# A change to a kernel

A Trainium2 kernel in raw Bass. Each change is traced through the code before it is run; then its result is given, and at the end why.

## The inputs

From the reference program:

~~~python
kernel_name = 'mk_prb_d2_jaxref_r4_2d0a06'
~~~

The reference program's inputs, by name, type and shape:

~~~text
L0_attn_seq_embeddings: float32 [8, 1024, 256]
L0_attn_in_proj_w: float32 [1024, 256]
L0_attn_conv_w: float32 [512, 1, 4]
L0_attn_conv_b: float32 [512]
L0_attn_x_proj_w: float32 [96, 512]
L0_attn_dt_proj_w: float32 [512, 64]
L0_attn_dt_proj_b: float32 [512]
L0_attn_A_log: float32 [512, 16]
L0_attn_D: float32 [512]
L0_attn_out_proj_w: float32 [256, 512]
L0_attn_ffn_w1: float32 [1024, 256]
L0_attn_ffn_b1: float32 [1024]
L0_attn_ffn_w2: float32 [256, 1024]
L0_attn_ffn_b2: float32 [256]
L0_ffn_scores: float32 [1024, 8]
L0_ffn_expert_weights: float32 [1024, 2]
L0_ffn_top_experts: int32 [1024, 2]
L0_ffn_w1: float32 [256, 2048]
L0_ffn_w2: float32 [2048, 256]
L1_attn_qkv_w: float32 [256, 768]
L1_attn_qkv_b: float32 [768]
L1_attn_w1_write: float32 [256, 64]
L1_attn_w2_write: float32 [256, 64]
L1_attn_w1_read: float32 [256, 64]
L1_attn_w2_read: float32 [256, 64]
L1_attn_memv_w: float32 [256, 256]
L1_attn_memv_b: float32 [256]
L1_attn_memg_w: float32 [256, 16]
L1_attn_memg_b: float32 [16]
L1_attn_mem_scale: float32 [16]
L1_attn_out_w: float32 [256, 256]
L1_attn_out_b: float32 [256]
L1_attn_J: float32 [6, 6]
L1_attn_decays: float32 [16]
L1_ffn_W1: float32 [1024, 256]
L1_ffn_b1: float32 [1024]
L1_ffn_W2: float32 [256, 1024]
L1_ffn_b2: float32 [256]
L1_ffn_scale: float32 []
~~~

## The kernel

This version passes the check below. Parts that the changes do not touch are left out, as marked.

~~~python
from contextlib import ExitStack
import concourse.bass as bass
from concourse import mybir
F32 = mybir.dt.float32
F32R = mybir.dt.float32r
BF16 = mybir.dt.bfloat16
ALU = mybir.AluOpType
ACT = mybir.ActivationFunctionType
AX_X = mybir.AxisListType.X
P = 128
B, S, D = 8, 1024, 256
NT = S // P
KD = D // P
HALF = 512
NC = S // HALF
TC = HALF // P
DI, NS, DTR, NCONV = 512, 16, 64, 4
MI = DI // P
FF = 1024
MF = FF // P
ME = 2048 // P
H, DH, NG = 16, 16, 8
VC = 2 * (DH + 1)
VW = 64
SLOTS = 4
NPQ = 21
FCH = 3
FR = 7 * H
EPS = 1e-5
CAP = 30.0
LN_UNITS = [("xt", c, k) for c in range(NC) for k in range(KD)]
WEIGHTS = [("in", KD * 2 * DI), ("xproj", MI * (DTR + 2 * NS)), ("dt", DI), ("oproj", MI * D), ("f1", KD * FF),
           ("f2", MF * D), ("qk", KD * 2 * D), ("ta", KD * 464), ("tb", KD * 320), ("out", KD * D),
           ("g1", KD * FF), ("g2", MF * D)]
PARAMS = [("convw", MI * NCONV), ("convb", MI), ("dtb", MI), ("alog", MI * NS), ("dskip", MI), ("fb1", MF),
          ("qkb", 4), ("gb1", MF), ("scale", 1), ("decay", 1), ("fb2", D), ("vb", D), ("mvb", D), ("mgb", H),
          ("mscale", H), ("outb", D), ("gb2", D), ("jdiag", 6 * H), ("ident", P), ("mask", P), ("maskt", P),
          ("sumpq", FCH * H), ("sel", VC), ("pick", 2 * NS), ("mean", P), ("ew", 2 * NT)]
def columns(layout):
    at, out = 0, {}
    for name, n in layout:
        out[name] = (at, at + n)
        at += n
    return out, at
W_AT, W_COLS = columns(WEIGHTS)
P_AT, P_COLS = columns(PARAMS)
def ring_plan(units):
    plan, owner, count = {}, {}, {"a": 0, "v": 0}
    for n, (name, banks, drainers) in enumerate(units):
        need = {"a": 0, "v": 0}
        for bank in banks:
            for who, k in owner.get(bank, {}).items():
                need[who] = max(need[who], k)
        for who in drainers:
            count[who] += 1
        for bank in banks:
            owner[bank] = {who: count[who] for who in drainers}
        assert name not in plan
        plan[name] = (banks, n + 1, need, dict(owner[banks[0]]))
    return plan
def narrow(names, start=0):
    return [(name, [4 + (start + i) % 4], who) for i, (name, who) in enumerate(names)]
# ... lines 63 to 80 left out
def layer1_names():
# ... lines 82 to 86 left out
    for ch in range(FCH):
        for c in range(NC):
            out += [(("fw", ch, c), "v"), (("fr", ch, c), "v")]
    out += [(("ms",), "v")]
    out += [(("qk", g, s, c), "av") for g in range(2) for s in range(2) for c in range(NC)]
    return out
def attention_events():
    ev = []
    def maxima(g):
        return [("sm", 2 * g + p, it) for p in range(2) for it in range(NT)]
    def exps(g):
        return [("st", 2 * g + p, jt) for p in range(2) for jt in range(NT)]
    for g in (0, 1):
        ev += maxima(g) + [("mt", g)]
    for g in range(NG):
        st, sm = exps(g), maxima(g + 2) if g + 2 < NG else []
        for i in range(len(st)):
            ev.append(st[i])
            if sm:
                ev.append(sm[i])
        if sm:
            ev.append(("mt", g + 2))
    out, late, turn = [], [], []
    for e in ev + [None] * (PV_LAG + TURN_LAG):
        if e:
            out.append(e)
        if e is None or e[0] == "st":
            if e:
                late.append(("pv",) + e[1:])
            if turn and turn[0][0] == 0:
                out.append(("ot", turn.pop(0)[1]))
            turn = [(n - 1, g) for n, g in turn]
            if late and (e is None or len(late) > PV_LAG):
                pv = late.pop(0)
                out.append(pv)
                if pv[1] % 2 == 1 and pv[2] == NT - 1:
                    turn.append((TURN_LAG - 1, pv[1] // 2))
    return out
PV_LAG = 2
TURN_LAG = 2
EVENTS = attention_events()
EXPS = [e for e in EVENTS if e[0] == "st"]
PT_RING = 3
LO_POOL = (4, 5, 6, 7)
WIDE = [[4, 5], [6, 7], [0, 1]]
# ... lines 132 to 142 left out
MOE_PLAN = ring_plan(narrow(moe_names()))
# ... lines 144 to 147 left out
ROW_PLAN = ring_plan(_units)
def lo_count(u, who):
    return sum(1 for e in EXPS[:u] if (e[2] in LO_POOL) == (who == "p"))
def build(nc, x_in, w_in, p_in, moe1_in, moe2_in, resid, out):
    ctx = ExitStack()
    with ctx:
        def sb(name, shape, dt=F32, where=ctx):
            return where.enter_context(nc.sbuf_tensor(name, shape, dt))
        def sem(name):
            return ctx.enter_context(nc.semaphore(name))
        w_all = sb("w_all", [P, W_COLS])
        p_all = sb("p_all", [P, P_COLS])
        x_row = sb("x_row", [P, NT, D])
        xT = sb("xT", [P, KD, S + 1])
        neg_a = sb("neg_a", [P, MI * NS])
# ... lines 163 to 174 left out
        def weight(name, k=None):
            a, b = W_AT[name]
            v = w_all[:, a:b]
            return v if k is None else v.rearrange("p (k n) -> p k n", k=k)
        def param(name):
            a, b = P_AT[name]
            return p_all[:, a:b]
# ... lines 182 to 185 left out
        def place(at, *buffers):
            views = []
            for name, shape, *dt in buffers:
                views.append(nc.alloc_sbuf_tensor_at(name, shape, dt[0] if dt else F32, offset=at))
                n = 4
                for extent in shape[1:]:
                    n *= extent
                at += -(-n // 32) * 32
            assert at <= arena_end, (at, arena_end)
            return views + [at]
        moe1, moe2, moe_xn, moe_h, _ = place(
            arena_at, ("moe1", [P, KD, ME * P]), ("moe2", [P, ME, D]), ("moe_xn", [P, NT, D]),
            ("moe_h", [P, 3, HALF]))
        (mix, raw, xm, delta, du, gate, dt_low, bc_parts, b_wide, decay, state, carry, mT, h0, _) = place(
# ... lines 200 to 204 left out
        (vals, z, rows, rden, seq, smax, body_at) = place(
            arena_at, ("vals", [P, NT * H * VC + VW], F32R), ("z", [P, NT, D]), ("rows", [P, 2, S], F32R),
            ("rden", [P, NT, 2]), ("seq", [P, NT, 2, DH]), ("smax", [P, NT, H]))
# ... lines 208 to 217 left out
            ("feat_r", [P, NT, NPQ * H]), ("gsum", [FR, 2, S + 1]), ("prod", [P, FCH, S]),
            ("gate_in", [P, NT, H]), ("mem_in", [P, NT, H]), ("gate8", [P, NT]))
        v_sum = feat_r[:, :, 0:D]
        qs, ks, parts_at = place(body_at, ("qs", [P, SLOTS, S], F32R), ("ks", [P, SLOTS, S], F32R))
        *parts1, pt_at = place(parts_at, *[(f"part1{i}", [P, S], F32R) for i in range(4)])
        exps, exps_hi, oT, _ = place(pt_at, ("exps", [P, PT_RING, S]), ("exps_hi", [P, PT_RING, S], F32R),
                                     ("oT", [P, S]))
        exps_lo, _ = place(pt_at, ("exps_lo", [P, PT_RING, S], F32R))
        *parts0, _ = place(pt_at, *[(f"part0{i}", [P, S], F32R) for i in range(4)])
        parts = [parts0, parts1]
        zT, g1, g2, h1, done, _ = place(
            body_at, ("zT", [P, KD, S]), ("g1", [P, KD, FF]), ("g2", [P, MF, D]), ("h1", [P, 3, HALF]),
            ("done", [P, NT // 2, 2, D]))
        ps = ctx.enter_context(nc.psum_tensor("ps", [P, 8, 512], F32))
# ... lines 232 to 234 left out
        def acc_tile(tt):
            return ps[:, tt // 2, (tt % 2) * D:(tt % 2 + 1) * D]
        params_in = sem("params_in")
        weights_in = sem("weights_in")
        moe_in = sem("moe_in")
        setup_v = sem("setup_v")
        setup_a = sem("setup_a")
        setup_p = sem("setup_p")
# ... lines 243 to 245 left out
        x_loaded = sem("x_loaded")
        chain_v = sem("chain_v")
        chain_a = sem("chain_a")
        chain_p = sem("chain_p")
        ring_filled = sem("ring_filled")
        drained_a = sem("drained_a")
        drained_v = sem("drained_v")
# ... lines 253 to 282 left out
        lines_sqrt = sem("lines_sqrt")
        lines_done = sem("lines_done")
        feat_w_done = sem("feat_w_done")
        feat_r_done = sem("feat_r_done")
        sig_done = sem("sig_done")
        ks_ones = sem("ks_ones")
        pt_read = sem("pt_read")
        exps_hi_done = sem("exps_hi_done")
        exps_lo_v = sem("exps_lo_v")
# ... lines 292 to 300 left out
        q_in = [sem(f"q_in{g}") for g in range(NG)]
        k_in = [sem(f"k_in{g}") for g in range(NG)]
        neg_in = [sem(f"neg_in{g}") for g in range(NG)]
        per_round = [
            x_loaded, chain_v, chain_a, chain_p, ring_filled, drained_a,
            drained_v, ln_var, ln_sqrt, xn_done, resid_in, pad_zero,
            tap_done, conv_done, silu_done, gate_done, bc_hi, dt_done,
            dl_clamped, dl_log, du_done, skip_done, decay_done, driven,
            scanned, weighed, state_read, y_gated, h_read, acc_read,
            row_sum, l1_clear, rows_in, outer_done, lines_read, lines_sq,
            lines_sqrt, lines_done, feat_w_done, feat_r_done, sig_done, ks_ones,
            pt_read, exps_hi_done, exps_lo_v, exps_lo_p, v_summed, vals_hi,
            vals_done, oT_done, seq_done, z_done, out_sum, out_left] + q_in + k_in + neg_in
        def claim(plan, unit):
            banks, _, need, _ = plan[unit]
            if need["a"]:
                nc.tensor.wait_ge(drained_a, need["a"])
            if need["v"]:
                nc.tensor.wait_ge(drained_v, need["v"])
            return ps[:, banks[0]:banks[-1] + 1, :].rearrange("p b n -> p (b n)")
        def full(eng, plan, unit):
            banks, ready, _, _ = plan[unit]
            eng.wait_ge(ring_filled, ready)
            return ps[:, banks[0]:banks[-1] + 1, :].rearrange("p b n -> p (b n)")
        def drained(eng, plan, unit, who):
            eng.wait_ge(drained_a if who == "a" else drained_v, plan[unit][3][who])
        chain = {"v": 0, "a": 0, "p": 0}
        def link(who, ins):
            chain[who] += 1
            signal = {"v": chain_v, "a": chain_a, "p": chain_p}[who]
            ins.then_inc(signal, 1)
            {"v": nc.vector, "a": nc.scalar, "p": nc.gpsimd}[who].wait_ge(signal, chain[who])
        def end_round(eng, n, leader=False):
            chain.update(v=0, a=0, p=0)
            eng.sem_inc(round_done, 1)
            if leader:
                eng.wait_ge(round_done, 5)
                for one in per_round + [round_done]:
                    eng.sem_clear(one)
                eng.sem_inc(round_go, 1)
            else:
                eng.wait_ge(round_go, n)
                eng.sem_inc(round_seen, 1)
        def wide(ap, middle):
            return ap.unsqueeze(1).broadcast_to([ap.shape[0], middle, ap.shape[1]])
        def tokens(t, n=P, shift=1):
            return slice(shift + t * P, shift + t * P + n)
        def products(eng, dst, c6):
            by_q = dst[:, :, :].rearrange("p t (q h) -> p t q h", h=H)
            at = 0
            for p in range(6):
                n = 6 - p
                last = eng.tensor_tensor(by_q[:, :, at:at + n, :],
                                         c6[:, :, :, p].unsqueeze(2).broadcast_to([P, NT, n, H]),
                                         c6[:, :, :, p:6].rearrange("p t h q -> p t q h"), ALU.mult)
                at += n
            return last
        block = ctx.enter_context(nc.Block())
        @block.sync
        def _(sp):
            sp.dma_start(p_all[:, :], p_in).then_inc(params_in, 16)
            sp.dma_start(x_row[:, :, :], x_in[0].rearrange("(t p) d -> p t d", p=P)).then_inc(x_loaded, 16)
            sp.dma_start(moe1[:, :, :], moe1_in).then_inc(moe_in, 16)
            sp.dma_start(moe2[:, :, :], moe2_in).then_inc(moe_in, 16)
            sp.dma_start(w_all[:, :], w_in).then_inc(weights_in, 16)
            sp.dma_start(resid[1:B], x_in[1:B]).then_inc(resid_out, 16)
            sp.wait_ge(x_loaded, 16)
            sp.wait_ge(acc_read, 2 * NC)
            sp.dma_start(resid[0].rearrange("(t p) d -> p t d", p=P), x_row[:, :, :]).then_inc(resid_out, 16)
            sp.wait_ge(resid_out, 32)
            end_round(sp, 1, leader=True)
            with sp.Fori(0, B) as b:
# ... lines 373 to 378 left out
                for r in range(8):
                    sp.dma_start(even[r:r + 1, (r % 4) * D:(r % 4 + 1) * D], xn1[1 + 2 * r:2 + 2 * r, 0, :])\
                      .then_inc(rows_in, 16)
                sp.dma_start(odd, xn1[2:18:2, 0, :]).then_inc(rows_in, 16)
                sp.dma_start(odd_hi[4:8, :], xn1[10:18:2, 0, :]).then_inc(rows_in, 16)
                sp.wait_ge(ks_ones, 1)
                def stack(g):
                    group = g // 4
                    q_hi, q_lo, k_hi, k_lo = parts[group]
                    for i in range(2):
                        for who in "av":
                            drained(sp, ROW_PLAN, ("qk", group, i, 1), who)
                    if g >= SLOTS:
                        full(sp, ROW_PLAN, ("st", 2 * (g - SLOTS) + 1, NT - 1))
                    for hi, lo, dst, signal, order in ((q_hi, q_lo, qs, q_in, "hhl"), (k_hi, k_lo, ks, k_in, "hlh")):
                        for half in range(2):
                            j = 2 * (g % 4) + half
                            for r, part in enumerate(order):
                                src = hi if part == "h" else lo
                                row = 64 * half + DH * r
                                sp.dma_start(dst[row:row + DH, g % SLOTS, :].bitcast(F32),
                                             src[DH * j:DH * (j + 1), :].bitcast(F32)).then_inc(signal[g], 16)
# ... lines 401 to 416 left out
                for i in range(NT // 2):
                    sp.wait_ge(out_sum, i + 1)
                    sp.dma_start(
                        out[bass.ds(b, 1), 2 * i * P:(2 * i + 2) * P, :].rearrange("a (t p) d -> p (a t) d", p=P),
                        done[:, i, :, :]).then_inc(out_left, 16)
                sp.wait_ge(out_left, 16 * (NT // 2))
                end_round(sp, b + 2, leader=True)
        @block.tensor
        def _(pe):
            mm, tp = nc.tensor.matmul, nc.tensor.transpose
            def normalised_T(plan, prefix, xn, base):
                for unit in LN_UNITS:
                    _, c, k = unit
# ... lines 430 to 434 left out
            def mlp(plan, tag, c, n_hidden, up, src, down, hidden, base, fresh):
                for m in range(n_hidden + 1):
                    if m < n_hidden:
                        bank = claim(plan, (tag, c, m))
                        for k in range(KD):
                            last = mm(bank, up[:, k, m * P:(m + 1) * P], src[k], start=(k == 0), stop=(k == KD - 1))
                        last.then_inc(ring_filled, 1)
                    if m >= 1:
                        j = m - 1
                        drained(pe, plan, (tag, c, j), "a")
                        for tt in range(TC):
                            last = mm(acc_tile(tt), hidden[:, (base + j) % 3, tt * P:(tt + 1) * P], down[:, j, :],
                                      start=(fresh and j == 0 and tt % 2 == 0), stop=(j == n_hidden - 1),
                                      skip_group_check=True)
                        last.then_inc(h_read, 1)
# ... lines 450 to 455 left out
                    pe.wait_ge(acc_read, 2 * c)
                mlp(MOE_PLAN, "h", c, ME, moe1, [xT[:, k, tokens(TC * c, HALF)] for k in range(KD)], moe2, moe_h,
                    ME * c, True)
            pe.wait_ge(weights_in, 16)
            pe.wait_ge(setup_a, 6)
            pe.wait_ge(setup_v, 3)
            end_round(pe, 1)
            def layer0(c):
# ... lines 464 to 532 left out
                    for k in range(KD):
                        mm(acc_tile(tt)[:, k * P:(k + 1) * P], mT[:, k, tt * P:(tt + 1) * P], ident,
                           is_transpose=True, start=(tt % 2 == 0 and k == 0), stop=False, skip_group_check=True)
                mlp(plan, "h", c, MF, weight("f1", KD), [mT[:, k, :] for k in range(KD)], weight("f2", MF), h0,
                    MF * c, False)
            def attention():
                plan = ROW_PLAN
                u = 0
                for e in EVENTS:
                    kind, h = e[0], e[1]
                    g, base = h // 2, 64 * (h % 2)
                    if kind == "sm":
                        it = e[2]
                        both = claim(plan, e)
                        if it == 0 and h % 2 == 0:
                            pe.wait_ge(q_in[g], 96)
                            pe.wait_ge(k_in[g], 96)
                        width = (it + 1) * P
                        for at in range(0, width, HALF):
                            n = min(HALF, width - at)
                            mm(both[:, at:at + n], qs[base:base + 48, g % SLOTS, it * P:(it + 1) * P],
                               ks[base:base + 48, g % SLOTS, at:at + n], start=True, stop=(at + n < width),
                               skip_group_check=True)
                        mm(both[:, it * P:width], ident_b[:, :], mask_b[:, 0, :], start=False, stop=True,
                           skip_group_check=True).then_inc(ring_filled, 1)
                    elif kind == "mt":
                        g = e[1]
# ... lines 560 to 564 left out
                    elif kind == "st":
# ... lines 566 to 569 left out
                        width = (NT - jt) * P
                        for at in range(0, width, HALF):
                            n = min(HALF, width - at)
                            mm(both[:, at:at + n], ks[base:base + 50, g % SLOTS, jt * P:(jt + 1) * P],
                               qs[base:base + 50, g % SLOTS, jt * P + at:jt * P + at + n], start=True, stop=(at > 0),
                               skip_group_check=True)
                        mm(both[:, 0:P], ident_b[:, :], mask_b[:, 1, :], start=False, stop=True,
                           skip_group_check=True).then_inc(ring_filled, 1)
                    elif kind == "pv":
                        jt = e[2]
# ... lines 580 to 609 left out
            def layer1():
# ... lines 611 to 644 left out
                for ch in range(FCH):
                    for c in range(NC):
                        for name, feat in (("fw", feat_w), ("fr", feat_r)):
                            bank = claim(plan, (name, ch, c))
                            for tt in range(TC):
                                last = tp(bank[0:FR, tt * P:(tt + 1) * P],
                                          feat[:, TC * c + tt, ch * FR:(ch + 1) * FR], ident)
                            last.then_inc(ring_filled, 1)
                bank = claim(plan, ("ms",))
                drained(pe, plan, ("fr", FCH - 1, NC - 1), "v")
                pick = param("sumpq").rearrange("p (c h) -> p c h", c=FCH)
                for t in range(NT):
                    for ch in range(FCH):
                        last = mm(bank[:, t * H:(t + 1) * H], prod[0:FR, ch, t * P:(t + 1) * P], pick[0:FR, ch, :],
                                  start=(ch == 0), stop=(ch == FCH - 1))
                last.then_inc(ring_filled, 1)
                w = weight("qk", KD)
                for g in range(2):
                    for i in range(2):
                        for c in range(NC):
                            bank = claim(plan, ("qk", g, i, c))
                            for k in range(KD):
                                last = mm(bank, w[:, k, i * D + g * P:i * D + (g + 1) * P],
                                          xT[:, k, tokens(TC * c, HALF)], start=(k == 0), stop=(k == KD - 1))
                            last.then_inc(ring_filled, 1)
                attention()
                for c in range(NC):
                    for k in range(KD):
# ... lines 673 to 718 left out
        def _(act):
            def f(out_, in_, func, **kw):
                return nc.scalar.activation(out_, in_, func, **kw)
# ... lines 722 to 801 left out
            def attention():
                plan = ROW_PLAN
                u = 0
                for e in EVENTS:
                    if e[0] == "mt":
                        g = e[1]
                        both = full(act, plan, e)
                        if g:
                            act.wait_ge(neg_in[g - 1], 32)
                        f(neg_hi, both[0:2, :], ACT.Copy, scale=-1.0).then_inc(drained_a, 1)
                    elif e[0] == "st":
                        h, jt = e[1], e[2]
                        both = full(act, plan, e)
                        if u == 0:
                            for slot in range(SLOTS):
                                act.wait_ge(q_in[slot], 96)
                                act.wait_ge(k_in[slot], 96)
                        if u >= PT_RING:
                            act.wait_ge(pt_read, u - PT_RING + 1)
                        width = (NT - jt) * P
                        f(exps[:, u % PT_RING, 0:width], both[:, 0:width], ACT.Exp,
                          scale=float(DH) ** -0.5).then_inc(drained_a, 1)
                        drained(act, plan, e, "a")
                        f(exps_hi[:, u % PT_RING, 0:width], exps[:, u % PT_RING, 0:width], ACT.Copy)\
                            .then_inc(exps_hi_done, 1)
                        u += 1
            def layer1():
# ... lines 829 to 842 left out
                for c in range(NC):
                    bank = full(act, plan, ("jw", c))
                    f(jlines[:, TC * c:TC * (c + 1), :, :].rearrange("p t h j -> p (t h j)"), bank[:, 0:TC * 6 * H],
                      ACT.Copy).then_inc(drained_a, 1)
                drained(act, plan, ("ms",), "v")
                f(mem_in[:, :, :], mem_in[:, :, :], ACT.Sigmoid).then_inc(sig_done, 1)
                f(gate_in[:, :, :], gate_in[:, :, :], ACT.Sigmoid).then_inc(sig_done, 1)
                act.wait_ge(ks_ones, 1)
                for g in range(2):
                    for i, hi in enumerate((parts[g][0], parts[g][2])):
                        for c in range(NC):
                            bank = full(act, plan, ("qk", g, i, c))
                            f(hi[:, c * HALF:(c + 1) * HALF], bank, ACT.Identity,
                              bias=param("qkb")[:, 2 * i + g:2 * i + g + 1]).then_inc(drained_a, 1)
                attention()
                for c in range(NC):
                    for k in range(KD):
                        bank = full(act, plan, ("zt", k, c))
                        f(zT[:, k, c * HALF:(c + 1) * HALF], bank, ACT.Copy).then_inc(drained_a, 1)
                for c in range(NC):
                    hidden(plan, "g", c, MF, ACT.Gelu, param("gb1"), h1, MF * (NC + c))
# ... lines 864 to 873 left out
        def _(dve):
            V = nc.vector
            def normalise(x, xn, n):
                for t in range(NT):
                    last = V.bn_stats(ln_stats[:, t, :], x[:, t, :])
                link("v", last)
                for t in range(NT):
                    last = V.bn_aggr(ln_mv[:, t, :], ln_stats[:, t, :])
                link("v", last)
                V.tensor_scalar(ln_std[:, :], ln_mv[:, :, 1], EPS, None, ALU.add).then_inc(ln_var, 1)
                dve.wait_ge(ln_sqrt, n)
                link("v", V.reciprocal(ln_rstd[:, :], ln_std[:, :]))
                for t in range(NT):
                    V.tensor_scalar(xn[:, t, :], x[:, t, :], ln_mv[:, t, 0:1], ln_rstd[:, t:t + 1], ALU.subtract,
                                    ALU.mult).then_inc(xn_done, 1)
# ... lines 889 to 990 left out
                                           ALU.subtract)
                    at += 3 - i
                last.then_inc(lines_read, 1)
            def memory():
                plan = ROW_PLAN
                V.memset(gsum[:, :, 0:1], 0.0)
                for t in range(NT):
                    bank = full(dve, plan, ("pa", t))
                    drained(dve, plan, ("pa", t), "a")
                    V.tensor_tensor(v_sum[:, t, :], bank[:, 0:D], param("vb"), ALU.add).then_inc(v_summed, 1)
                    V.tensor_tensor(gate_in[:, t, :], bank[:, 448:464], param("mgb"), ALU.add)\
                        .then_inc(drained_v, 1)
                    bank = full(dve, plan, ("pb", t))
                    drained(dve, plan, ("pb", t), "a")
                    V.tensor_tensor(z[:, t, :], bank[:, 0:D], param("mvb"), ALU.add).then_inc(drained_v, 1)
                    if t >= 1:
                        line_coordinates(t - 1)
                line_coordinates(NT - 1)
                dve.wait_ge(lines_read, NT)
                square = feat_w[:, :, 0:2 * H * 6].rearrange("p t (h j) -> p t h j", j=6)
                flat = "p t h j -> p (t h) j"
                link("v", V.tensor_tensor(square, lines[:, :, :, :], lines[:, :, :, :], ALU.mult))
                V.tensor_reduce(norm[:, :].rearrange("p (t h) -> p t h", t=NT), square, AX_X, ALU.add)\
                    .then_inc(lines_sq, 1)
                dve.wait_ge(lines_sqrt, 1)
                link("v", V.tensor_scalar(norm[:, :], norm[:, :], 1e-12, None, ALU.max))
                link("v", V.reciprocal(norm[:, :], norm[:, :]))
                V.tensor_tensor(lines[:, :, :, :].rearrange(flat), lines[:, :, :, :].rearrange(flat),
                                norm[:, :].unsqueeze(2).broadcast_to([P, NT * 2 * H, 6]), ALU.mult)\
                    .then_inc(lines_done, 1)
                drained(dve, plan, ("jw", NC - 1), "a")
                products(V, feat_w, jlines[:, :, :, :]).then_inc(feat_w_done, 1)
                rate = param("decay")[0:FR, :]
                for ch in range(FCH):
                    for c in range(NC):
                        bank = full(dve, plan, ("fw", ch, c))
                        g = gsum[:, ch % 2]
                        V.tensor_tensor_scan(g[:, 1 + c * HALF:1 + (c + 1) * HALF],
                                             rate.broadcast_to([FR, HALF]), bank[0:FR, :],
                                             g[:, HALF:HALF + 1] if c else 0.0, ALU.mult, ALU.add)\
                            .then_inc(drained_v, 1)
                        drained(dve, plan, ("fw", ch, c), "v")
                        bank = full(dve, plan, ("fr", ch, c))
                        V.scalar_tensor_tensor(prod[0:FR, ch, c * HALF:(c + 1) * HALF], g[:, c * HALF:(c + 1) * HALF],
                                               rate, bank[0:FR, :], ALU.mult, ALU.mult).then_inc(drained_v, 1)
                bank = full(dve, plan, ("ms",))
                V.tensor_tensor(mem_in[:, :, :], bank[:, 0:NT * H].rearrange("p (t h) -> p t h", t=NT),
                                wide(param("mscale"), NT), ALU.mult).then_inc(drained_v, 1)
                dve.wait_ge(sig_done, 2)
                link("v", V.tensor_tensor(mem_in[:, :, :], mem_in[:, :, :], gate_in[:, :, :], ALU.mult))
                link("v", V.tensor_reduce(gate8[:, :], mem_in[:, :, :], AX_X, ALU.add))
                link("v", V.tensor_scalar(gate8[:, :], gate8[:, :], 1.0 / H, None, ALU.mult))
                for t in range(NT):
                    last = V.tensor_scalar(z[:, t, :], z[:, t, :], gate8[:, t:t + 1], None, ALU.mult)
                link("v", last)
            def attention():
                plan = ROW_PLAN
                u = 0
                for e in EVENTS:
                    kind = e[0]
                    if kind == "sm":
                        h, it = e[1], e[2]
                        both = full(dve, plan, e)
                        V.tensor_reduce(smax[:, it, h:h + 1], both[:, 0:(it + 1) * P], AX_X, ALU.max)\
                            .then_inc(drained_v, 1)
                    elif kind == "mt":
                        drained(dve, plan, e, "a")
                        V.scalar_tensor_tensor(neg_lo, full(dve, plan, e)[0:2, :], -1.0,
                                               neg_hi.bitcast(F32), ALU.mult, ALU.subtract)\
                            .then_inc(drained_v, 1)
                    elif kind == "pv":
                        h, jt = e[1], e[2]
                        if jt not in LO_POOL:
                            dve.wait_ge(exps_hi_done, u + 1)
                            at = (slice(None), u % PT_RING, slice(0, (NT - jt) * P))
                            V.tensor_tensor(exps_lo[at], exps[at],
                                            exps_hi[at].bitcast(F32), ALU.subtract)\
                                .then_inc(exps_lo_v, 1)
                        u += 1
                        if jt in (TC - 1, NT - 1):
                            half = slice(0, HALF) if jt < TC else slice(HALF, S)
                            dve.wait_ge(pt_read, u)
                            if h >= 2 and h % 2 == 0 and jt < TC:
                                full(dve, plan, ("ot", h // 2 - 1))
                            V.tensor_copy(oT[VW * (h % 2):VW * (h % 2 + 1), half], pv_acc[:, half])\
                                .then_inc(oT_done, 1)
                    elif kind == "ot":
                        g = e[1]
                        bank = full(dve, plan, e)[:, 0:NT * VC].rearrange("p (t h d) -> p t h d", t=NT, h=2)
                        link("v", V.reciprocal(rden[:, :, :], bank[:, :, :, DH]))
                        V.tensor_tensor(seq[:, :, :, :], bank[:, :, :, 0:DH],
                                        rden[:, :, :].unsqueeze(3).broadcast_to([P, NT, 2, DH]), ALU.mult)\
                            .then_inc(drained_v, 1)
                        drained(dve, plan, e, "v")
                        part = z[:, :, g * 2 * DH:(g + 1) * 2 * DH]
                        last = V.tensor_tensor(part, part, seq[:, :, :, :].rearrange("p t h d -> p t (h d)"), ALU.add)
                last.then_inc(z_done, 1)
            def layer1():
                plan = ROW_PLAN
                normalise(x_row, xn1, 3)
                memory()
                for g in range(2):
                    for i, (hi, lo) in enumerate((parts[g][0:2], parts[g][2:4])):
                        for c in range(NC):
                            bank = full(dve, plan, ("qk", g, i, c))
                            drained(dve, plan, ("qk", g, i, c), "a")
                            half = slice(c * HALF, (c + 1) * HALF)
                            V.scalar_tensor_tensor(lo[:, half], bank, param("qkb")[:, 2 * i + g:2 * i + g + 1],
                                                   hi[:, half].bitcast(F32), ALU.add, ALU.subtract)\
                                .then_inc(drained_v, 1)
                attention()
                scale = param("scale")
                w1, w2 = weight("g1", KD), weight("g2", MF)
# ... lines 1104 to 1132 left out
        def _(pool):
            G = nc.gpsimd
# ... lines 1135 to 1153 left out
            def layer1():
                plan = ROW_PLAN
                pool.wait_ge(xn_done, NT + 1)
                G.memset(odd_hi, 0.0)
                G.memset(even, 0.0).then_inc(l1_clear, 1)
                G.memset(vals_by_head[:, :, :, 0, DH].bitcast(F32), 1.0)
                G.memset(vals_by_head[:, :, :, 1, DH].bitcast(F32), 0.0)
# ... lines 1161 to 1174 left out
                G.tensor_tensor(vals_by_head[:, :, :, 1, 0:DH], by_head,
                                vals_by_head[:, :, :, 0, 0:DH].bitcast(F32), ALU.subtract).then_inc(vals_done, 1)
                pool.wait_ge(vals_done, 1)
                pool.wait_ge(lines_done, 1)
                products(G, feat_r, lines[:, :, H:2 * H, :]).then_inc(feat_r_done, 1)
                pool.wait_ge(rows_in, 160)
                drained(pool, plan, ("ms",), "v")
                G.memset(ks[:, :, :].bitcast(F32), 1.0).then_inc(ks_ones, 1)
                for u, (_, _, jt) in enumerate(EXPS):
                    if jt in LO_POOL:
                        pool.wait_ge(exps_hi_done, u + 1)
                        at = (slice(None), u % PT_RING, slice(0, (NT - jt) * P))
                        G.tensor_tensor(exps_lo[at], exps[at],
# ... lines 1188 to 1199 left out
def kernel(**inputs):
# ... lines 1201 to 1263 left out
    args = [nc.dram_tensor(k, v.shape, mybir.dt.from_np(v.dtype), kind="ExternalInput").ap()
            for k, v in arrays.items()]
    resid = nc.dram_tensor("resid", (B, S, D), F32, kind="Internal").ap()
    out = nc.dram_tensor("out", (B, S, D), F32, kind="ExternalOutput").ap()
# ... lines 1268 to 1270 left out
~~~

## The check

Each version is built for the chip and then run in the instruction-level simulator with its race detector on. The run must end, and the outputs must be finite and agree with the reference within bounds. A version can fail by a data race, a semaphore race, a deadlock, NaN or inf, wrong values, a read of memory that it has not written, or a refusal by the build. The simulator fills memory that was never written with NaN and refuses most reads of bytes that still belong to an earlier tile.

## Change 1, to the kernel above

~~~diff
--- before.py
+++ after.py
@@ -29,9 +29,8 @@
 EPS = 1e-5
 CAP = 30.0
 LN_UNITS = [("xt", c, k) for c in range(NC) for k in range(KD)]
-WEIGHTS = [("in", KD * 2 * DI), ("xproj", MI * (DTR + 2 * NS)), ("dt", DI), ("oproj", MI * D), ("f1", KD * FF),
-           ("f2", MF * D), ("qk", KD * 2 * D), ("ta", KD * 464), ("tb", KD * 320), ("out", KD * D),
-           ("g1", KD * FF), ("g2", MF * D)]
+WEIGHTS = [("in", KD * 2 * DI), ("xproj", MI * (DTR + 2 * NS)), ("dt", DI), ("oproj", MI * D), ("qk", KD * 2 * D), ("ta", KD * 464), ("tb", KD * 320), ("out", KD * D),
+           ("g1", KD * FF), ("g2", MF * D), ("f1", KD * FF), ("f2", MF * D)]
 PARAMS = [("convw", MI * NCONV), ("convb", MI), ("dtb", MI), ("alog", MI * NS), ("dskip", MI), ("fb1", MF),
           ("qkb", 4), ("gb1", MF), ("scale", 1), ("decay", 1), ("fb2", D), ("vb", D), ("mvb", D), ("mgb", H),
           ("mscale", H), ("outb", D), ("gb2", D), ("jdiag", 6 * H), ("ident", P), ("mask", P), ("maskt", P),
@@ -42,7 +41,8 @@
         out[name] = (at, at + n)
         at += n
     return out, at
-W_AT, W_COLS = columns(WEIGHTS)
+W_AT, W_ALL_COLS = columns(WEIGHTS)
+W_COLS = W_AT["f1"][0]
 P_AT, P_COLS = columns(PARAMS)
 def ring_plan(units):
     plan, owner, count = {}, {}, {"a": 0, "v": 0}
@@ -87,9 +87,9 @@
     for ch in range(FCH):
         for c in range(NC):
             out += [(("fw", ch, c), "v"), (("fr", ch, c), "v")]
+    out += [(("qk", 0, i, c), "av") for i in range(2) for c in range(NC)]
     out += [(("ms",), "v")]
-    out += [(("qk", g, s, c), "av") for g in range(2) for s in range(2) for c in range(NC)]
-    return out
+    return out + [(("qk", 1, i, c), "av") for i in range(2) for c in range(NC)]
 def attention_events():
     ev = []
     def maxima(g):
@@ -156,6 +156,8 @@
         def sem(name):
             return ctx.enter_context(nc.semaphore(name))
         w_all = sb("w_all", [P, W_COLS])
+        mlp0_at = -(-nc.sbuf_base // 32) * 32
+        sb("mlp0_place", [P, W_ALL_COLS - W_COLS + 8])
         p_all = sb("p_all", [P, P_COLS])
         x_row = sb("x_row", [P, NT, D])
         xT = sb("xT", [P, KD, S + 1])
@@ -193,6 +195,10 @@
                 at += -(-n // 32) * 32
             assert at <= arena_end, (at, arena_end)
             return views + [at]
+        w_mlp0, = place(mlp0_at, ("w_mlp0", [P, W_ALL_COLS - W_COLS]))[:-1]
+        k_odd, = place(mlp0_at, ("k_odd", [P, SLOTS, S], F32R))[:-1]
+        w_up0 = w_mlp0[:, 0:KD * FF].rearrange("p (k n) -> p k n", k=KD)
+        w_down0 = w_mlp0[:, KD * FF:].rearrange("p (k n) -> p k n", k=MF)
         moe1, moe2, moe_xn, moe_h, _ = place(
             arena_at, ("moe1", [P, KD, ME * P]), ("moe2", [P, ME, D]), ("moe_xn", [P, NT, D]),
             ("moe_h", [P, 3, HALF]))
@@ -218,10 +224,11 @@
             ("feat_r", [P, NT, NPQ * H]), ("gsum", [FR, 2, S + 1]), ("prod", [P, FCH, S]),
             ("gate_in", [P, NT, H]), ("mem_in", [P, NT, H]), ("gate8", [P, NT]))
         v_sum = feat_r[:, :, 0:D]
-        qs, ks, parts_at = place(body_at, ("qs", [P, SLOTS, S], F32R), ("ks", [P, SLOTS, S], F32R))
-        *parts1, pt_at = place(parts_at, *[(f"part1{i}", [P, S], F32R) for i in range(4)])
-        exps, exps_hi, oT, _ = place(pt_at, ("exps", [P, PT_RING, S]), ("exps_hi", [P, PT_RING, S], F32R),
-                                     ("oT", [P, S]))
+        qs, k_even, pt_at = place(body_at, ("qs", [P, SLOTS, S], F32R), ("k_even", [P, SLOTS, S], F32R))
+        exps, exps_hi, *parts1, oT, _ = place(
+            pt_at, ("exps", [P, PT_RING, S]), ("exps_hi", [P, PT_RING, S], F32R),
+            *[(f"part1{i}", [P, S], F32R) for i in range(4)], ("oT", [P, S]))
+        ks = [k_even, k_odd]
         exps_lo, _ = place(pt_at, ("exps_lo", [P, PT_RING, S], F32R))
         *parts0, _ = place(pt_at, *[(f"part0{i}", [P, S], F32R) for i in range(4)])
         parts = [parts0, parts1]
@@ -236,6 +243,7 @@
             return ps[:, tt // 2, (tt % 2) * D:(tt % 2 + 1) * D]
         params_in = sem("params_in")
         weights_in = sem("weights_in")
+        mlp0_in = sem("mlp0_in")
         moe_in = sem("moe_in")
         setup_v = sem("setup_v")
         setup_a = sem("setup_a")
@@ -285,7 +293,9 @@
         feat_w_done = sem("feat_w_done")
         feat_r_done = sem("feat_r_done")
         sig_done = sem("sig_done")
-        ks_ones = sem("ks_ones")
+        gates_read = sem("gates_read")
+        k_odd_clear = sem("k_odd_clear")
+        stacks_clear = sem("stacks_clear")
         pt_read = sem("pt_read")
         exps_hi_done = sem("exps_hi_done")
         exps_lo_v = sem("exps_lo_v")
@@ -302,13 +312,13 @@
         k_in = [sem(f"k_in{g}") for g in range(NG)]
         neg_in = [sem(f"neg_in{g}") for g in range(NG)]
         per_round = [
-            x_loaded, chain_v, chain_a, chain_p, ring_filled, drained_a,
+            x_loaded, mlp0_in, chain_v, chain_a, chain_p, ring_filled, drained_a,
             drained_v, ln_var, ln_sqrt, xn_done, resid_in, pad_zero,
             tap_done, conv_done, silu_done, gate_done, bc_hi, dt_done,
             dl_clamped, dl_log, du_done, skip_done, decay_done, driven,
             scanned, weighed, state_read, y_gated, h_read, acc_read,
             row_sum, l1_clear, rows_in, outer_done, lines_read, lines_sq,
-            lines_sqrt, lines_done, feat_w_done, feat_r_done, sig_done, ks_ones,
+            lines_sqrt, gates_read, lines_done, feat_w_done, feat_r_done, sig_done, k_odd_clear, stacks_clear,
             pt_read, exps_hi_done, exps_lo_v, exps_lo_p, v_summed, vals_hi,
             vals_done, oT_done, seq_done, z_done, out_sum, out_left] + q_in + k_in + neg_in
         def claim(plan, unit):
@@ -362,7 +372,8 @@
             sp.dma_start(x_row[:, :, :], x_in[0].rearrange("(t p) d -> p t d", p=P)).then_inc(x_loaded, 16)
             sp.dma_start(moe1[:, :, :], moe1_in).then_inc(moe_in, 16)
             sp.dma_start(moe2[:, :, :], moe2_in).then_inc(moe_in, 16)
-            sp.dma_start(w_all[:, :], w_in).then_inc(weights_in, 16)
+            sp.dma_start(w_all[:, :], w_in[:, 0:W_COLS]).then_inc(weights_in, 16)
+            sp.dma_start(w_mlp0[:, :], w_in[:, W_COLS:]).then_inc(weights_in, 16)
             sp.dma_start(resid[1:B], x_in[1:B]).then_inc(resid_out, 16)
             sp.wait_ge(x_loaded, 16)
             sp.wait_ge(acc_read, 2 * NC)
@@ -381,7 +392,8 @@
                       .then_inc(rows_in, 16)
                 sp.dma_start(odd, xn1[2:18:2, 0, :]).then_inc(rows_in, 16)
                 sp.dma_start(odd_hi[4:8, :], xn1[10:18:2, 0, :]).then_inc(rows_in, 16)
-                sp.wait_ge(ks_ones, 1)
+                sp.wait_ge(k_odd_clear, 1)
+                sp.wait_ge(stacks_clear, 1)
                 def stack(g):
                     group = g // 4
                     q_hi, q_lo, k_hi, k_lo = parts[group]
@@ -390,8 +402,12 @@
                             drained(sp, ROW_PLAN, ("qk", group, i, 1), who)
                     if g >= SLOTS:
                         full(sp, ROW_PLAN, ("st", 2 * (g - SLOTS) + 1, NT - 1))
-                    for hi, lo, dst, signal, order in ((q_hi, q_lo, qs, q_in, "hhl"), (k_hi, k_lo, ks, k_in, "hlh")):
-                        for half in range(2):
+                        for row in (48, 112):
+                            sp.dma_start(qs[row:row + 2, g % SLOTS, :].bitcast(F32),
+                                         k_odd[0:2, g % SLOTS, :].bitcast(F32)).then_inc(q_in[g], 16)
+                    for half in range(2):
+                        for hi, lo, dst, signal, order in ((q_hi, q_lo, qs, q_in, "hhl"),
+                                                           (k_hi, k_lo, ks[half], k_in, "hlh")):
                             j = 2 * (g % 4) + half
                             for r, part in enumerate(order):
                                 src = hi if part == "h" else lo
@@ -419,7 +435,10 @@
                     sp.dma_start(
                         out[bass.ds(b, 1), 2 * i * P:(2 * i + 2) * P, :].rearrange("a (t p) d -> p (a t) d", p=P),
                         done[:, i, :, :]).then_inc(out_left, 16)
+                    if i == 0:
+                        sp.dma_start(w_mlp0[:, :], w_in[:, W_COLS:]).then_inc(mlp0_in, 16)
                 sp.wait_ge(out_left, 16 * (NT // 2))
+                sp.wait_ge(mlp0_in, 16)
                 end_round(sp, b + 2, leader=True)
         @block.tensor
         def _(pe):
@@ -456,7 +475,7 @@
                     pe.wait_ge(acc_read, 2 * c)
                 mlp(MOE_PLAN, "h", c, ME, moe1, [xT[:, k, tokens(TC * c, HALF)] for k in range(KD)], moe2, moe_h,
                     ME * c, True)
-            pe.wait_ge(weights_in, 16)
+            pe.wait_ge(weights_in, 32)
             pe.wait_ge(setup_a, 6)
             pe.wait_ge(setup_v, 3)
             end_round(pe, 1)
@@ -533,25 +552,25 @@
                     for k in range(KD):
                         mm(acc_tile(tt)[:, k * P:(k + 1) * P], mT[:, k, tt * P:(tt + 1) * P], ident,
                            is_transpose=True, start=(tt % 2 == 0 and k == 0), stop=False, skip_group_check=True)
-                mlp(plan, "h", c, MF, weight("f1", KD), [mT[:, k, :] for k in range(KD)], weight("f2", MF), h0,
+                mlp(plan, "h", c, MF, w_up0, [mT[:, k, :] for k in range(KD)], w_down0, h0,
                     MF * c, False)
             def attention():
                 plan = ROW_PLAN
                 u = 0
                 for e in EVENTS:
                     kind, h = e[0], e[1]
-                    g, base = h // 2, 64 * (h % 2)
+                    g = h // 2
                     if kind == "sm":
                         it = e[2]
                         both = claim(plan, e)
                         if it == 0 and h % 2 == 0:
-                            pe.wait_ge(q_in[g], 96)
+                            pe.wait_ge(q_in[g], 96 if g < SLOTS else 128)
                             pe.wait_ge(k_in[g], 96)
                         width = (it + 1) * P
                         for at in range(0, width, HALF):
                             n = min(HALF, width - at)
-                            mm(both[:, at:at + n], qs[base:base + 48, g % SLOTS, it * P:(it + 1) * P],
-                               ks[base:base + 48, g % SLOTS, at:at + n], start=True, stop=(at + n < width),
+                            mm(both[:, at:at + n], qs[:, g % SLOTS, it * P:(it + 1) * P],
+                               ks[h % 2][:, g % SLOTS, at:at + n], start=True, stop=(at + n < width),
                                skip_group_check=True)
                         mm(both[:, it * P:width], ident_b[:, :], mask_b[:, 0, :], start=False, stop=True,
                            skip_group_check=True).then_inc(ring_filled, 1)
@@ -570,8 +589,8 @@
                         width = (NT - jt) * P
                         for at in range(0, width, HALF):
                             n = min(HALF, width - at)
-                            mm(both[:, at:at + n], ks[base:base + 50, g % SLOTS, jt * P:(jt + 1) * P],
-                               qs[base:base + 50, g % SLOTS, jt * P + at:jt * P + at + n], start=True, stop=(at > 0),
+                            mm(both[:, at:at + n], ks[h % 2][:, g % SLOTS, jt * P:(jt + 1) * P],
+                               qs[:, g % SLOTS, jt * P + at:jt * P + at + n], start=True, stop=(at > 0),
                                skip_group_check=True)
                         mm(both[:, 0:P], ident_b[:, :], mask_b[:, 1, :], start=False, stop=True,
                            skip_group_check=True).then_inc(ring_filled, 1)
@@ -650,6 +669,16 @@
                                 last = tp(bank[0:FR, tt * P:(tt + 1) * P],
                                           feat[:, TC * c + tt, ch * FR:(ch + 1) * FR], ident)
                             last.then_inc(ring_filled, 1)
+                w = weight("qk", KD)
+                def project(g):
+                    for i in range(2):
+                        for c in range(NC):
+                            bank = claim(plan, ("qk", g, i, c))
+                            for k in range(KD):
+                                last = mm(bank, w[:, k, i * D + g * P:i * D + (g + 1) * P],
+                                          xT[:, k, tokens(TC * c, HALF)], start=(k == 0), stop=(k == KD - 1))
+                            last.then_inc(ring_filled, 1)
+                project(0)
                 bank = claim(plan, ("ms",))
                 drained(pe, plan, ("fr", FCH - 1, NC - 1), "v")
                 pick = param("sumpq").rearrange("p (c h) -> p c h", c=FCH)
@@ -658,15 +687,7 @@
                         last = mm(bank[:, t * H:(t + 1) * H], prod[0:FR, ch, t * P:(t + 1) * P], pick[0:FR, ch, :],
                                   start=(ch == 0), stop=(ch == FCH - 1))
                 last.then_inc(ring_filled, 1)
-                w = weight("qk", KD)
-                for g in range(2):
-                    for i in range(2):
-                        for c in range(NC):
-                            bank = claim(plan, ("qk", g, i, c))
-                            for k in range(KD):
-                                last = mm(bank, w[:, k, i * D + g * P:i * D + (g + 1) * P],
-                                          xT[:, k, tokens(TC * c, HALF)], start=(k == 0), stop=(k == KD - 1))
-                            last.then_inc(ring_filled, 1)
+                project(1)
                 attention()
                 for c in range(NC):
                     for k in range(KD):
@@ -844,16 +865,18 @@
                     bank = full(act, plan, ("jw", c))
                     f(jlines[:, TC * c:TC * (c + 1), :, :].rearrange("p t h j -> p (t h j)"), bank[:, 0:TC * 6 * H],
                       ACT.Copy).then_inc(drained_a, 1)
-                drained(act, plan, ("ms",), "v")
-                f(mem_in[:, :, :], mem_in[:, :, :], ACT.Sigmoid).then_inc(sig_done, 1)
-                f(gate_in[:, :, :], gate_in[:, :, :], ACT.Sigmoid).then_inc(sig_done, 1)
-                act.wait_ge(ks_ones, 1)
-                for g in range(2):
+                def keep_hi(g):
                     for i, hi in enumerate((parts[g][0], parts[g][2])):
                         for c in range(NC):
                             bank = full(act, plan, ("qk", g, i, c))
                             f(hi[:, c * HALF:(c + 1) * HALF], bank, ACT.Identity,
                               bias=param("qkb")[:, 2 * i + g:2 * i + g + 1]).then_inc(drained_a, 1)
+                keep_hi(0)
+                drained(act, plan, ("ms",), "v")
+                f(mem_in[:, :, :], mem_in[:, :, :], ACT.Sigmoid).then_inc(sig_done, 1)
+                f(gate_in[:, :, :], gate_in[:, :, :], ACT.Sigmoid).then_inc(sig_done, 1)
+                act.wait_ge(gates_read, 1)
+                keep_hi(1)
                 attention()
                 for c in range(NC):
                     for k in range(KD):
@@ -991,6 +1014,15 @@
                                            ALU.subtract)
                     at += 3 - i
                 last.then_inc(lines_read, 1)
+            def keep_lo(g):
+                for i, (hi, lo) in enumerate((parts[g][0:2], parts[g][2:4])):
+                    for c in range(NC):
+                        bank = full(dve, ROW_PLAN, ("qk", g, i, c))
+                        drained(dve, ROW_PLAN, ("qk", g, i, c), "a")
+                        half = slice(c * HALF, (c + 1) * HALF)
+                        V.scalar_tensor_tensor(lo[:, half], bank, param("qkb")[:, 2 * i + g:2 * i + g + 1],
+                                               hi[:, half].bitcast(F32), ALU.add, ALU.subtract)\
+                            .then_inc(drained_v, 1)
             def memory():
                 plan = ROW_PLAN
                 V.memset(gsum[:, :, 0:1], 0.0)
@@ -1020,6 +1052,7 @@
                     .then_inc(lines_done, 1)
                 drained(dve, plan, ("jw", NC - 1), "a")
                 products(V, feat_w, jlines[:, :, :, :]).then_inc(feat_w_done, 1)
+                dve.wait_ge(feat_w_done, 1)
                 rate = param("decay")[0:FR, :]
                 for ch in range(FCH):
                     for c in range(NC):
@@ -1033,6 +1066,7 @@
                         bank = full(dve, plan, ("fr", ch, c))
                         V.scalar_tensor_tensor(prod[0:FR, ch, c * HALF:(c + 1) * HALF], g[:, c * HALF:(c + 1) * HALF],
                                                rate, bank[0:FR, :], ALU.mult, ALU.mult).then_inc(drained_v, 1)
+                keep_lo(0)
                 bank = full(dve, plan, ("ms",))
                 V.tensor_tensor(mem_in[:, :, :], bank[:, 0:NT * H].rearrange("p (t h) -> p t h", t=NT),
                                 wide(param("mscale"), NT), ALU.mult).then_inc(drained_v, 1)
@@ -1042,7 +1076,8 @@
                 link("v", V.tensor_scalar(gate8[:, :], gate8[:, :], 1.0 / H, None, ALU.mult))
                 for t in range(NT):
                     last = V.tensor_scalar(z[:, t, :], z[:, t, :], gate8[:, t:t + 1], None, ALU.mult)
-                link("v", last)
+                last.then_inc(gates_read, 1)
+                dve.wait_ge(gates_read, 1)
             def attention():
                 plan = ROW_PLAN
                 u = 0
@@ -1089,15 +1124,7 @@
                 plan = ROW_PLAN
                 normalise(x_row, xn1, 3)
                 memory()
-                for g in range(2):
-                    for i, (hi, lo) in enumerate((parts[g][0:2], parts[g][2:4])):
-                        for c in range(NC):
-                            bank = full(dve, plan, ("qk", g, i, c))
-                            drained(dve, plan, ("qk", g, i, c), "a")
-                            half = slice(c * HALF, (c + 1) * HALF)
-                            V.scalar_tensor_tensor(lo[:, half], bank, param("qkb")[:, 2 * i + g:2 * i + g + 1],
-                                                   hi[:, half].bitcast(F32), ALU.add, ALU.subtract)\
-                                .then_inc(drained_v, 1)
+                keep_lo(1)
                 attention()
                 scale = param("scale")
                 w1, w2 = weight("g1", KD), weight("g2", MF)
@@ -1154,6 +1181,9 @@
             def layer1():
                 plan = ROW_PLAN
                 pool.wait_ge(xn_done, NT + 1)
+                link("p", G.memset(k_odd[0:64, :, :].bitcast(F32), 0.0))
+                G.memset(k_odd[64:128, :, :].bitcast(F32), 1.0).then_inc(k_odd_clear, 1)
+                pool.wait_ge(k_odd_clear, 1)
                 G.memset(odd_hi, 0.0)
                 G.memset(even, 0.0).then_inc(l1_clear, 1)
                 G.memset(vals_by_head[:, :, :, 0, DH].bitcast(F32), 1.0)
@@ -1177,9 +1207,13 @@
                 pool.wait_ge(vals_done, 1)
                 pool.wait_ge(lines_done, 1)
                 products(G, feat_r, lines[:, :, H:2 * H, :]).then_inc(feat_r_done, 1)
+                pool.wait_ge(feat_r_done, 1)
+                pool.wait_ge(feat_w_done, 1)
                 pool.wait_ge(rows_in, 160)
-                drained(pool, plan, ("ms",), "v")
-                G.memset(ks[:, :, :].bitcast(F32), 1.0).then_inc(ks_ones, 1)
+                link("p", G.memset(qs[:, :, :].bitcast(F32), 0.0))
+                link("p", G.memset(k_even[64:128, :, :].bitcast(F32), 0.0))
+                G.memset(k_even[32:64, :, :].bitcast(F32), 1.0).then_inc(stacks_clear, 1)
+                pool.wait_ge(stacks_clear, 1)
                 for u, (_, _, jt) in enumerate(EXPS):
                     if jt in LO_POOL:
                         pool.wait_ge(exps_hi_done, u + 1)
~~~

### Trace

1. Hunks in order.
 - WEIGHTS moves f1 and f2 to the end; W_COLS now stops at f1.
 - layer1_names puts the qk group 0 units before `ms`, group 1 after.
 - `mlp0_place` is allocated; `w_mlp0` and `k_odd` alias it.
 - `ks` becomes `[k_even, k_odd]`; parts1 moves behind exps_hi.
 - Semaphores mlp0_in, gates_read, k_odd_clear and stacks_clear arrive; ks_ones goes.
 - SP: split weight load, two waits, zero-reset DMAs of qs rows 48 and 112 for g >= 4, reload of w_mlp0.
 - PE: weights_in 32, full-128-row sm/st operands, q_in 128 for late g, project(0) before ms.
 - ACT keep_hi, DVE keep_lo, and new Pool memsets and waits.

2. Weight storage. f1 is 2·1024 = 2048 columns and f2 is 8·256 = 2048, so w_mlp0 is 4096 columns, 16384 B. k_odd is 4·1024·4 = 16384 B, the same. The reservation adds 8 words, 32 B, which covers rounding up to 32. `place` checks arena_end, defined in left-out lines; w_all shrinks by what this takes, so net growth is about 32 B. w_up0 and w_down0 split at 2048, matching f1 then f2. The packing of w_in in `kernel` is left out; the slice `w_in[:, W_COLS:]` needs its full width.

3. First use of w_mlp0. Two DMAs add 16 each to weights_in; PE waits 32, the full total, so neither can be half landed. Later rounds use the reload, and SP waits `mlp0_in, 16` before end_round. mlp0_in is in per_round and is cleared. Closed.

4. Can the k_odd memset overwrite f1/f2 while layer 0 reads them? Pool first does `pool.wait_ge(xn_done, NT + 1)`, the first tile of layer 1's `normalise(x_row, xn1, 3)` if layer 0 gives NT. By then every bn_stats over x_row is linked, so x_row must hold both halves of layer 0's output, drained from the accumulators that the last MLP matmul fills. finish_layer0 is left out, and the NT count is not printed. The same wait already lets Pool write the layer 1 `vals` over layer 0's arena, which fits this reading.

5. Reload against attention: it follows `out_sum, 1`. DVE reaches that only after results of PE's final MLP, which follows every st matmul in program order; the Trainium skill states that matmuls complete in order. Stack DMAs into k_odd were waited by PE at k_in 96, and reset DMAs reading k_odd at q_in 128. Ordered.

6. Ring order. Units: ..., fr(2,1), qk0 ×4, ms, qk1 ×4. PE claims project(0), ms, project(1). ACT drains qk0 then qk1; DVE drains fr, qk0, ms, qk1. The narrow ring has four banks, so ms claims the bank of qk(0,0,0) and needs its ACT and DVE drains. keep_hi(0) precedes ACT's ms wait, and keep_lo(0) precedes DVE's. No cycle. ACT's sigmoids wait ms's DVE drain; DVE then waits sig_done 2; gates_read follows; keep_hi(1) follows that. PE's project(1) fifth-back claims need only ms and qk0 drains. Closed.

7. Row algebra. Even head: k_even rows 0–47 are k (DMA), 48–63 are 1, 64–127 are 0. Memset 32:64 to 1 precedes stacks_clear, and the DMA then covers 32–47. Rows 0–31 have no memset, but the hlh DMA rows 0, 16, 32 each cover 16 rows. Odd: k_odd rows 0–63 are 0, 64–111 k, 112–127 are 1. qs is zero in 48–63 and 112–127 at the start. For sm the ones meet zeros; for st they meet the two negated-maximum parts in rows 48–49 or 112–113, as the old 50-row slice did. Values agree, and no row is unwritten.

8. Slot reuse, g = 4: qs rows 48–49 and 112–113 still hold group 0's maxima. The two resets copy k_odd[0:2], zero throughout attention, and raise q_in[4] to 32 + 96 = 128. PE waits 128, both heads before any sm. They start after `full(... st 2*(g-4)+1, NT-1)`, the last reader of the slot. For g = 0..3 the total is 96 and both PE and ACT wait 96. The neg DMAs of g follow mt(g), which follows all sm(g). g = 7 repeats this with slot 3. Each half reaches k_in 48, total 96.

9. Does early writing hit live buffers? qs and k_even take body_at + 0..32768, parts0 32768..49152, exps/exps_hi to 57344, parts1 57344..73728, oT to 77824, the old total. The list before feat_r is left out, so the exact feat_w address cannot be formed. Pool's memset waits feat_w_done, feat_r_done and rows_in, so lines and jlines are consumed. If feat_w begins at or after 32768, feat_r (10752 B) ends past 54272, clear of parts0, and gsum and prod fall past it. ACT's first parts0 write waits qk(0,0,0) filled, after all feature transposes. parts1 may meet gsum, prod; keep_hi(1) waits gates_read, and keep_lo(1) is later on DVE. The residue is the unseen prefix of the layout.

10. First exps write over parts0: ACT waits q_in and k_in 96 for slots 0–3, all readers of parts0. parts1 is no longer under exps, so stacks 4–7 may read it during attention.

11. Removed waits: ACT and SP lose ks_ones; SP gains both clear waits, and ACT's protection is step 9's. Pool loses the ms wait, replaced by the feature waits. gates_read sits on the last z op; chain "v" counts one link fewer consistently. Pool memset ranges start at 0, 32 and 64 in SBUF, which is legal, and GpSimd touches no PSUM. Consecutive Pool memsets carry link waits, as the skill's warning about Pool cores demands for shared data.

12. `base` is removed in PE attention; the printed sm and st no longer use it, and the pv lines are left out.

13. Weighing: no printed line yields a fault. The riskiest new access is the early qs/k_even memset over layer 1 scratch, closed by the waits on feat_w_done, feat_r_done and rows_in, up to the unseen layout; a data race there would be the likeliest failure. Forecast: it should pass.

Verdict before the run: it passes the check (chance of passing: 73 in 100).

### Result

The version passed the check.

## Why change 1 passed

A near version failed with a data race:

~~~text
RaceCondition: Serialization hazard (Pool instruction with Q7 core 0 writing SBUF partitions 64-79 then Pool instruction with Q7 core 4 writing SBUF partitions 64-79): the earlier instruction is Pool instruction #47 and engine Pool is only synchronized with Pool instructions through #45 when the current instruction issues; two Q7 cores both reading, or both writing, the same 16 SBUF partitions at the same time can corrupt data and hang the Pool engine (seen on trn2 hardware). Make the Pool engine wait for the earlier instruction's completion before it issues the current one.
Earlier instruction:
[cut]
~~~

From that version to this one:

~~~diff
--- before.py
+++ after.py
@@ -1182,6 +1182,7 @@
                 plan = ROW_PLAN
                 pool.wait_ge(xn_done, NT + 1)
-                G.memset(k_odd[0:64, :, :].bitcast(F32), 0.0)
+                link("p", G.memset(k_odd[0:64, :, :].bitcast(F32), 0.0))
                 G.memset(k_odd[64:128, :, :].bitcast(F32), 1.0).then_inc(k_odd_clear, 1)
+                pool.wait_ge(k_odd_clear, 1)
                 G.memset(odd_hi, 0.0)
                 G.memset(even, 0.0).then_inc(l1_clear, 1)
@@ -1210,7 +1211,8 @@
                 pool.wait_ge(feat_w_done, 1)
                 pool.wait_ge(rows_in, 160)
-                G.memset(qs[:, :, :].bitcast(F32), 0.0)
-                G.memset(k_even[64:128, :, :].bitcast(F32), 0.0)
+                link("p", G.memset(qs[:, :, :].bitcast(F32), 0.0))
+                link("p", G.memset(k_even[64:128, :, :].bitcast(F32), 0.0))
                 G.memset(k_even[32:64, :, :].bitcast(F32), 1.0).then_inc(stacks_clear, 1)
+                pool.wait_ge(stacks_clear, 1)
                 for u, (_, _, jt) in enumerate(EXPS):
                     if jt in LO_POOL:
~~~

The easiest place to break was Pool's run of new memsets. Q7 cores count from an operand's start partition, so `k_odd[64:128, :, :]` has core 0 on partitions 64-79, while an operand starting at 0 has core 4 there. The message states the deciding rule: two cores writing the same 16 partitions unordered is a hazard. The Trainium skill's GPSIMD page agrees that consecutive Pool instructions are no barrier between cores.

The near version's message has core 0 first, then core 4. That order fits `k_odd[64:128]` as #47, following an unlinked `k_odd[0:64]`. The later instruction is likely a following memset, such as `G.memset(vals_by_head[:, :, :, 0, DH]...)`; shapes of `odd_hi` and `even` are left out. `pool.wait_ge(k_odd_clear, 1)` now closes it.

The second group had the same hazard in the other order: `qs` (core 4 on 64-79) before `k_even[64:128]` (core 0). `link("p", ...)` orders those. `k_even[32:64]` puts core 0 on 32-47, where a start-0 operand has core 2; the link on `qs` covers the earlier side, and `pool.wait_ge(stacks_clear, 1)` the later `exps_lo` writes. This second group failing alone was not run.

On a chip. No chip run of this version is shown, and a pass in the simulator leaves that open.

The trace in hindsight. The forecast was right. Step 11 touched the deciding place, but not the mapping from start partitions, and only for "shared data". Its "Consecutive Pool memsets carry link waits" is false: three are linked (`k_odd[0:64]`, `qs`, `k_even[64:128]`), two are closed by `k_odd_clear` and `stacks_clear`, and `odd_hi` and `even` show no wait. Step 9's "clear of parts0" is false on its own layout: `feat_r` would span 43520-54272 and overlap `parts0` at 32768-49152; the PE transposes preceding `project(0)` order that. Step 6's "fifth-back" should be four back. Step 10's "parts1 is no longer under exps" is false, since the old layout already placed `parts1` before `pt_at`, where `exps` began; of `parts0` and `parts1`, only `parts0` shared bytes with `exps`, then as now. Steps 2, 4, 5 and 9 leaned on left-out lines; the pass settles their ordering doubts for the simulator only.

To carry over. When adding GpSimd memsets that start at different partitions, work out which Q7 core covers each 16 partitions, counting from each operand's start, and check for a completion wait between any two instructions in which different cores write the same ones.
